# A change to a kernel

A Trainium2 kernel in Tile. Each change is traced through the code before it is run; then its result is given, and at the end why.

## The inputs

From the reference program:

~~~python
kernel_name = 'mk_seq_postln_d1_jaxref_r4_21fde0'
_drawn_inputs = setup_inputs
def setup_inputs(seed: int=0):
    np.random.seed(seed)
    _w = jnp.asarray
    def _L0_attn_setup():
        import jax, jax.numpy as jnp
        import numpy as np
        D_MODEL = 512
        NUM_HEADS = 16
        HEAD_DIM = D_MODEL // NUM_HEADS
        def _rotary(x, head_dim):
            T = x.shape[-2]
            pos = jnp.arange(T, dtype=jnp.float32)[:, None]
            dim = jnp.arange(head_dim // 2, dtype=jnp.float32)[None, :]
            angle = pos * (1.0 / jnp.power(10000.0, 2.0 * dim / head_dim))
            cos = jnp.cos(angle)
            sin = jnp.sin(angle)
            x1 = x[..., :head_dim // 2]
            x2 = x[..., head_dim // 2:]
            return jnp.concatenate([x1 * cos - x2 * sin, x2 * cos + x1 * sin], axis=-1)
        key = jax.random.key(seed)
        ks = jax.random.split(key, 9)
        B, T, D, H, HD = (2, 512, D_MODEL, NUM_HEADS, HEAD_DIM)
        s = 1.0 / np.sqrt(D)
        return {'x': jax.random.normal(ks[0], (B, T, D), jnp.float32), 'Wq': jax.random.normal(ks[1], (D, D), jnp.float32) * s, 'bq': jnp.zeros((D,), jnp.float32), 'Wk': jax.random.normal(ks[2], (D, HD), jnp.float32) * s, 'bk': jnp.zeros((HD,), jnp.float32), 'Wv': jax.random.normal(ks[3], (D, HD), jnp.float32) * s, 'bv': jnp.zeros((HD,), jnp.float32), 'Wo': jax.random.normal(ks[4], (D, D), jnp.float32) * s, 'bo': jnp.zeros((D,), jnp.float32)}
    _L0_attn_in = _L0_attn_setup()
    def _L0_ffn_setup():
        import jax, jax.numpy as jnp
        import numpy as np
        EPS = 1e-08
        def _quantize(w):
            gamma = jnp.mean(jnp.abs(w))
            return jnp.clip(jnp.round(w / (gamma + EPS)), -1.0, 1.0)
        def _bitlinear(x, w):
            return jnp.matmul(x, _quantize(w).T)
        key = jax.random.key(seed)
        k1, k2, k3, k4 = jax.random.split(key, 4)
        d, h = (512, 1408)
        x = jax.random.normal(k1, (4, 512, d), dtype=jnp.float32)
        w1 = jax.random.normal(k2, (h, d), dtype=jnp.float32)
        w2 = jax.random.normal(k3, (h, d), dtype=jnp.float32)
        w3 = jax.random.normal(k4, (d, h), dtype=jnp.float32)
        return {'x': x, 'w1': w1, 'w2': w2, 'w3': w3}
    _L0_ffn_in = _L0_ffn_setup()
    _d = {'L0_attn_x': _L0_attn_in['x'], 'L0_attn_Wq': _L0_attn_in['Wq'], 'L0_attn_bq': _L0_attn_in['bq'], 'L0_attn_Wk': _L0_attn_in['Wk'], 'L0_attn_bk': _L0_attn_in['bk'], 'L0_attn_Wv': _L0_attn_in['Wv'], 'L0_attn_bv': _L0_attn_in['bv'], 'L0_attn_Wo': _L0_attn_in['Wo'], 'L0_attn_bo': _L0_attn_in['bo'], 'L0_ffn_w1': _L0_ffn_in['w1'], 'L0_ffn_w2': _L0_ffn_in['w2'], 'L0_ffn_w3': _L0_ffn_in['w3']}
    _x0 = _d['L0_attn_x']
    _d['L0_attn_x'] = jax.random.normal(jax.random.fold_in(jax.random.key(seed), 1), (4, 512, 512), dtype=_x0.dtype)
    del _x0
    return _d
def setup_inputs(seed=0):
    import zlib
    import numpy as np
    out = dict(_drawn_inputs(seed))
    spreads = {'L0_attn_bq': (0.0, 0.553),
     'L0_attn_bk': (0.0, 0.764),
     'L0_attn_bv': (0.0, 0.1),
     'L0_attn_bo': (0.0, 0.1)}
    factors = {}
    for name, (base, spread) in spreads.items():
        noise = np.random.default_rng([zlib.crc32(name.encode()), seed]).standard_normal(out[name].shape)
        drawn = base * np.exp(spread * noise) if base else spread * noise
        out[name] = jnp.asarray(drawn.astype(out[name].dtype))
    for name, factor in factors.items():
        out[name] = (out[name] * factor).astype(out[name].dtype)
    return out
~~~

## The kernel

This version passes the check below.

~~~python
from contextlib import ExitStack
import concourse.bass as bass
import concourse.tile as tile
from concourse import mybir
from concourse.bass import ts
from concourse.masks import make_identity
from concourse._compat import with_exitstack
F32 = mybir.dt.float32
F32R = mybir.dt.float32r
BF16 = mybir.dt.bfloat16
I32 = mybir.dt.int32
AF = mybir.ActivationFunctionType
ALU = mybir.AluOpType
AX = mybir.AxisListType
PSUM = bass.MemoryType.PSUM
DRAM = bass.MemoryType.DRAM
P = 128
HD = 32
HALF = HD // 2
LN_EPS = 1e-5
Q_EPS = 1e-8
@with_exitstack
def postln_block(
    ctx: ExitStack,
    tc: tile.TileContext,
    x: bass.AP,
    xT: bass.AP,
    wq: bass.AP,
    bq: bass.AP,
    wkv: bass.AP,
    bkv: bass.AP,
    wo: bass.AP,
    bo: bass.AP,
    wf: bass.AP,
    cos: bass.AP,
    sin: bass.AP,
    out: bass.AP,
):
    nc = tc.nc
    B, T, D = x.shape
    NC = D // P
    NT = T // P
    NF = wf.shape[1]
    NG = P // HD
    SCALE = 1.0 / float(HD) ** 0.5
    W = 512
    WARM = 24
    const = ctx.enter_context(tc.tile_pool(name="const", bufs=1))
    small = ctx.enter_context(tc.tile_pool(name="small", bufs=2))
    work = ctx.enter_context(tc.tile_pool(name="work", bufs=2))
    xp = ctx.enter_context(tc.tile_pool(name="xp", bufs=8))
    hp = ctx.enter_context(tc.tile_pool(name="hp", bufs=8))
    wp = ctx.enter_context(tc.tile_pool(name="wp", bufs=4))
    esp = ctx.enter_context(tc.tile_pool(name="esp", bufs=6))
    dram = ctx.enter_context(tc.tile_pool(name="dram", bufs=1, space=DRAM))
    ps_sc = ctx.enter_context(tc.tile_pool(name="ps_sc", bufs=2, space=PSUM))
    ps_acc = ctx.enter_context(tc.tile_pool(name="ps_acc", bufs=1, space=PSUM))
    ps_mm = ctx.enter_context(tc.tile_pool(name="ps_mm", bufs=2, space=PSUM))
    pin = tc.keep_in_program_order
    class InOrder:
        def __init__(self, engine):
            self.engine = engine
        def __getattr__(self, name):
            return lambda *args, **kw: pin(getattr(self.engine, name)(*args, **kw))
    act, dve, pool = InOrder(nc.scalar), InOrder(nc.vector), InOrder(nc.gpsimd)
    def mm(out, lhsT, rhs, start, stop):
        pin(nc.tensor.matmul(out, lhsT=lhsT, rhs=rhs, start=start, stop=stop))
    def move(out, in_):
        pin(nc.sync.dma_start(out=out, in_=in_))
    def transpose(out, in_, identity):
        pin(nc.tensor.transpose(out, in_, identity))
    ident = const.tile([P, P], F32, name="ident")
    make_identity(nc, ident)
    ones = const.tile([P, P], F32, name="ones")
    pool.memset(ones, 1.0)
    ones_r = const.tile([P, P], F32R, name="ones_r")
    pool.memset(ones_r.bitcast(F32), 1.0)
    eps_t = const.tile([P, 1], F32, name="eps_t")
    pool.memset(eps_t, LN_EPS)
    eps_q = const.tile([P, 1], F32, name="eps_q")
    pool.memset(eps_q, Q_EPS)
    wkv_sb = hp.tile([P, NC, P], F32, tag="h", name="wkv_sb")
    wq_sb = [hp.tile([P, NC, P], F32, tag="h", name="wq_sb") for _ in range(NC)]
    cos_sb = hp.tile([P, T], F32, tag="h", name="cos_sb")
    sin_sb = hp.tile([P, T], F32, tag="h", name="sin_sb")
    wo_sb = const.tile([P, NC, D], F32, name="wo_sb")
    bq_sb = const.tile([P, 2 * NC], F32, name="bq_sb")
    bkv_sb = const.tile([P, 2], F32, name="bkv_sb")
    bo_sb = const.tile([P, D], F32, name="bo_sb")
    class Batch:
        def __init__(self):
            self.transposed = -1
            self.projected = False
            self.negm, self.mx, self.ctxT, self.xT = {}, {}, {}, []
            self.qd, self.q = {}, {}
            self.done = 0
    batches = [Batch() for _ in range(B)]
    chunks = iter([(b, c) for b in range(B) for c in range(NC)])
    def load_xT(n):
        for _ in range(n):
            b, c = next(chunks, (None, None))
            if b is not None:
                batches[b].xT.append(work.tile([P, T], F32, tag="xT", name="xT", bufs=6))
                move(batches[b].xT[c], xT[b, :, c, :])
    move(bkv_sb, bkv)
    move(bq_sb, bq)
    move(wkv_sb, wkv)
    load_xT(NC)
    move(wq_sb[0], wq[:, 0])
    move(cos_sb, cos)
    move(sin_sb, sin)
    for c in range(1, NC):
        move(wq_sb[c], wq[:, c])
    load_xT(2)
    spare = esp.tile([P, 2, T], F32, tag="es", name="spare")
    for c in range(2):
        next(chunks)
        batches[1].xT.append(spare[:, c, :])
        move(spare[:, c, :], xT[1, :, 2 + c, :])
    warm = small.tile([P, 1], F32, tag="row", name="warm")
    act.activation(warm, ones[:, 0:1], AF.Exp)
    warm = ps_mm.tile([P, P], F32, tag="mm", name="warm")
    for _ in range(WARM):
        mm(warm, ones, ones, True, True)
    kept = [[dram.tile([P, W], F32R, name=f"w{m}_{f}") for f in range(NF)] for m in range(3)]
    def quantized():
        order = ((0, False), (1, False), (0, True), (2, False), (1, True), (2, True))
        jobs = [(m, last, f) for m, last in order for f in range(NF)]
        means = {}
        for n, (m, last) in enumerate(order):
            if not last:
                for k, step in ((2, 0), (6, 1), (10, 2)):
                    means[(n + 1) * NF + k] = (m, step)
        raws, part, row, pg, hi, waiting = {}, {}, {}, {}, {}, []
        def load(k):
            if k < len(jobs):
                m, _, f = jobs[k]
                tag, bufs = ("wd", 5) if k % 2 else ("wg", 4)
                raws[k] = wp.tile([P, W], F32, tag=tag, name="raw", bufs=bufs)
                pool.dma_start(out=raws[k], in_=wf[m, f])
        def mean(m, step):
            if step == 0:
                row[m] = small.tile([P, 1], F32, tag="row", name="row")
                dve.tensor_reduce(row[m], part[m], AX.X, ALU.add)
            elif step == 1:
                pg[m] = ps_mm.tile([P, 1], F32, tag="mm", name="pg")
                mm(pg[m], ones, row[m], True, True)
                gamma = small.tile([P, 1], F32, tag="gamma", name="gamma")
                act.activation(gamma, pg[m], AF.Identity, scale=1.0 / (NF * W * P), bias=eps_q)
                row[m] = gamma
            else:
                hi[m] = small.tile([P, 1], F32, tag="hi", name="hi")
                act.mul(hi[m], row[m], 0.5)
        AHEAD = 4
        for k in range(AHEAD):
            load(k)
        for k, (m, last, f) in enumerate(jobs):
            load(k + AHEAD)
            if k in means:
                mean(*means[k])
            raw = raws.pop(k)
            if not last:
                if f == 0:
                    part[m] = small.tile([P, NF], F32, tag="part", name="part", bufs=3)
                junk = work.tile([P, W], BF16, tag="th", name="junk")
                act.activation(junk, raw, AF.Abs, accum_out=part[m][:, f : f + 1])
            else:
                if now > PER:
                    sgn = ps_acc.tile([P, W], F32, tag="den", name="sgn")
                else:
                    sgn = work.tile([P, W], BF16, tag="th", name="sgn")
                act.activation(sgn, raw, AF.Sign, bias=hi[m])
                dve.scalar_tensor_tensor(raw, raw, hi[m], sgn, ALU.is_gt, ALU.min)
                waiting.append((kept[m][f], raw))
            if len(waiting) > 2 or k + 1 == len(jobs):
                for w, q in waiting[: 1 if k + 1 < len(jobs) else 3]:
                    pool.dma_start(out=w.bitcast(F32), in_=q)
                del waiting[:1]
            yield
    swap = [(i + HALF) % HD for i in range(HD)]
    def halves(head, tail, whole):
        act.copy(head, whole)
        pool.tensor_tensor(tail, whole, head.bitcast(F32), ALU.subtract)
    def turn(outs, ps, bias, turned, n, apart):
        a = work.tile([P, T], F32, tag="rot_c", name="a")
        if apart:
            r = work.tile([P, T], F32, tag="rot_a", name="r", bufs=1)
            act.activation(r[0:n], ps[0:n], AF.Identity, bias=bias[0:n])
        dve.scalar_tensor_tensor(a[0:n], ps[0:n], bias[0:n], cos_sb[0:n], ALU.add, ALU.mult)
        if apart:
            yield
            w = work.tile([P, T], F32, tag="rot_b", name="w", bufs=1)
            dve.stream_shuffle(w[0:n], r[0:n], swap)
            dve.tensor_tensor(w[0:n], w[0:n], sin_sb[0:n], ALU.mult)
        else:
            w = ps
            dve.stream_shuffle(ps[0:n], ps[0:n], swap)
            dve.scalar_tensor_tensor(ps[0:n], ps[0:n], turned[0:n], sin_sb[0:n], ALU.add, ALU.mult)
        for out, rows in outs:
            engine = pool if apart and out.shape[0] == HD else dve
            engine.tensor_tensor(out, a[rows], w[rows], ALU.add)
        yield
    def project_in(b):
        s = batches[b]
        n = P - HD
        while now < NC * NT * (b - 2):
            yield 0
        pk = ps_mm.tile([P, T], F32, tag="mm", name="pk")
        for c in range(NC):
            mm(pk, wkv_sb[:, c, :], s.xT[c], c == 0, c == NC - 1)
            if c == 1:
                yield -1.8
        kv = work.tile([P, T], F32, tag="kv", name="kv", bufs=1)
        act.activation(kv[n:P], pk[n:P], AF.Identity, bias=bkv_sb[n:P, 0:1])
        s.kT = work.tile([P, T], F32, tag="kT", name="kT", bufs=3)
        rotation = turn(
            [(s.kT[0:n], slice(0, n)), (s.kT[n:P], slice(0, HD))],
            pk, bkv_sb[:, 0:1], bkv_sb[:, 1:2], n, now < 0,
        )
        next(rotation)
        yield 1.8
        next(rotation, None)
        if b > 0:
            late.append((slot + 2, split_k(b)))
        for c in range(NC):
            while b + 1 == B and c + 2 >= NC and not batches[0].projected:
                yield 0
            pq = ps_mm.tile([P, T], F32, tag="mm", name="pq")
            for d in range(NC):
                mm(pq, wq_sb[c][:, d, :], s.xT[d], d == 0, d == NC - 1)
                if d == 1:
                    yield -1.8
            if b == 0:
                if c == 0:
                    room = work.tile([P, NC, T], F32, tag="y0", name="room", bufs=1)
                q = s.q[c] = room[:, c, :]
            else:
                q = work.tile([P, T], F32, tag="q", name="q")
            rotation = turn(
                [(q, slice(0, P))], pq, bq_sb[:, c : c + 1], bq_sb[:, NC + c : NC + c + 1], P, now < 0
            )
            next(rotation)
            if c == 0:
                pv = ps_mm.tile([P, NT, HD], F32, tag="mm", name="pv")
                for t in range(NT):
                    transpose(pv[:, t, :], kv[n:P, ts(t, P)], ident[n:P, n:P])
                s.v = work.tile([P, NT, HD], F32, tag="v", name="v", bufs=3)
                act.copy(s.v, pv)
            yield 1.8
            next(rotation, None)
            if b > 0:
                late.append((slot + 1, store_q(b, c, q)))
            s.done = c + 1
        load_xT(NC if b == 0 else 2)
    def split_k(b):
        s = batches[b]
        s.kr = work.tile([P, T], F32R, tag="kr", name="kr", bufs=3)
        act.copy(s.kr, s.kT)
        low = slice(P // 2, P)
        pool.tensor_tensor(s.kr[low], s.kT[low], s.kr[low].bitcast(F32), ALU.subtract)
        yield
    def store_q(b, c, q):
        q2 = work.tile([P, 2, T], F32R, tag="q2", name="q2")
        halves(q2[:, 0, :], q2[:, 1, :], q)
        yield
        whole = dram.tile([P, T], F32, tag="qw", name="qw", bufs=B * NC)
        parts = dram.tile([NG, 2, HD, T], F32R, tag="qp", name="qp", bufs=B * NC)
        move(whole, q)
        for i in range(NG):
            move(
                parts[i].rearrange("n r t -> r n t").bitcast(F32), q2[ts(i, HD)].bitcast(F32)
            )
        batches[b].qd[c] = (whole, parts)
        yield
    def load_q(b, c):
        q = batches[b].q[c] = work.tile([P, T], F32, tag="qT", name="qT", bufs=3)
        move(q, batches[b].qd[c][0])
    def load_head(b, c, i):
        q = work.tile([P, T], F32R, tag="qr", name="qr", bufs=5)
        for n in range(2):
            move(
                q[ts(n, P // 2)].bitcast(F32),
                batches[b].qd[c][1][i].rearrange("n r t -> (n r) t").bitcast(F32),
            )
        return q
    def row_maxima(b, c, t, j):
        s = batches[b]
        if t == 0 and j == 0:
            s.mx[c] = small.tile([P, NG, NT], F32, tag="mx", name="mx")
        ps = ps_sc.tile([P, 2, T], F32, tag="sc", name="pmax")
        for i in range(2):
            rows = ts(2 * j + i, HD)
            mm(ps[:, i, :], s.q[c][rows, ts(t, P)], s.kT[rows, :], True, True)
        dve.tensor_reduce(s.mx[c][:, 2 * j : 2 * j + 2, t], ps, AX.X, ALU.max)
    def maximum(b, c, i, chunks, q):
        s = batches[b]
        if i == 0 and chunks[0] == 0:
            s.mx[c] = small.tile([P, NG, NT], F32, tag="mx", name="mx")
        if len(chunks) == 1:
            ps = ps_acc.tile([P, 1, T], F32, tag="den", name="pmax")
        else:
            ps = ps_sc.tile([P, 2, T], F32, tag="sc", name="pmax")
        for n, t in enumerate(chunks):
            mm(ps[:, n, :], q[:, ts(t, P)], s.kr, True, True)
        dve.tensor_reduce(s.mx[c][:, i, chunks[0] : chunks[-1] + 1], ps, AX.X, ALU.max)
    def spread(b, c):
        s = batches[b]
        pm = ps_mm.tile([NG * NT, P], F32, tag="mm", name="pm")
        transpose(pm, s.mx[c].rearrange("p i t -> p (i t)"), ident)
        m = small.tile([NG * NT, 2, P], F32R, tag="m", name="m")
        mH, mL = m[:, 0, :], m[:, 1, :]
        act.mul(mH, pm, -1.0)
        dve.scalar_tensor_tensor(mL, pm, -1.0, mH.bitcast(F32), ALU.mult, ALU.subtract)
        s.negm[c] = work.tile([P, T], F32R, tag="negm", name="negm", bufs=3)
        yield
        rows = dram.tile([2, NG, T], F32, tag="rows", name="rows", bufs=3)
        move(rows.rearrange("n i (t k) -> (i t) n k", k=P), m.bitcast(F32))
        yield
        for n in range(2):
            move(s.negm[c].bitcast(F32).rearrange("(i r) k -> i r k", r=HD)[:, n], rows[n])
        yield
    def scores(b, c, t):
        s = batches[b]
        pss = []
        for j in range(2):
            ps = ps_sc.tile([P, 2, T], F32, tag="sc", name="ps")
            pss.append(ps)
            for i in range(2):
                rows = ts(2 * j + i, HD)
                mm(ps[:, i, :], s.kT[rows, ts(t, P)], s.q[c][rows, :], True, False)
        for j, ps in enumerate(pss):
            for i in range(2):
                rows = slice(HD * (2 * j + i), HD * (2 * j + i) + 2)
                mm(ps[:, i, :], ones_r[rows, :], s.negm[c][rows, :], False, True)
        es = []
        for j, ps in enumerate(pss):
            e = esp.tile([P, 2, T], F32, tag="es", name="es")
            act.activation(e, ps, AF.Exp, scale=SCALE)
            es.append(e)
        if b > 0:
            if t == 0:
                s.first = es
            elif t == 1:
                s.total = [work.tile([P, 2, T], F32, tag=f"total{j}", name="total", bufs=1) for j in range(2)]
                for j in range(2):
                    for i in range(2):
                        pool.tensor_tensor(
                            s.total[j][:, i, :], s.first[j][:, i, :], es[j][:, i, :], ALU.add
                        )
            else:
                for j in range(2):
                    for i in range(2):
                        pool.tensor_tensor(
                            s.total[j][:, i, :], s.total[j][:, i, :], es[j][:, i, :], ALU.add
                        )
        return es
    def columns(out, left, right, start, stop):
        for i in range(NG):
            mm(out[ts(i, HD), :], left, right[i // 2][:, i % 2, :], start, stop)
    def weigh(b, c, t, es):
        s = batches[b]
        if t == 0:
            s.acc = ps_acc.tile([P, T], F32, tag="acc", name="acc")
            s.ctxT[c] = work.tile([P, T], F32, tag="ctxT", name="ctxT", bufs=6)
        columns(s.acc, s.v[:, t, :], es, t == 0, t == NT - 1)
        if t == NT - 1:
            act.copy(s.ctxT[c], s.acc)
    def count(b, c, t, es):
        s = batches[b]
        if t == 0:
            s.den = ps_acc.tile([P, T], F32, tag="den", name="den")
        columns(s.den, ones[:, 0:HD], es, t == 0, t == NT - 1)
    def normalize(b, c):
        s = batches[b]
        if b > 0:
            s.den = ps_acc.tile([P, T], F32, tag="den", name="den")
            columns(s.den, ones[:, 0:HD], s.total, True, True)
        sums = work.tile([P, T], F32, tag="sums", name="sums", bufs=1)
        act.copy(sums, s.den)
        yield
        flat = [dram.tile([NG, T], F32, tag=f"flat{i}", name="flat", bufs=3) for i in range(2)]
        move(flat[0], sums.rearrange("(i r) k -> i r k", r=HD)[:, 0])
        yield
        few = small.tile([P, NG * T // P], F32, tag="few", name="few")
        move(few, flat[0].rearrange("i (r j) -> (i r) j", r=HD))
        yield
        if c + 1 < NC:
            yield
        dve.reciprocal(few, few)
        move(flat[1].rearrange("i (r j) -> (i r) j", r=HD), few)
        yield
        rden = work.tile([P, T], F32, tag="rden", name="rden", bufs=1)
        for i in range(NG):
            move(rden[ts(i, HD), :], flat[1][i].partition_broadcast(HD))
        yield
        if c + 1 < NC:
            yield
        pool.tensor_tensor(s.ctxT[c], s.ctxT[c], rden, ALU.mult)
        yield
    def layernorm(hs, mv, root=False):
        n = len(hs)
        v, y, a, shift = (
            small.tile([P, NT], F32, tag=f"ln{k}", name="ln")[:, 0:n] for k in range(4)
        )
        if root:
            act.activation(v, mv[:, :, 1], AF.Sqrt, bias=eps_t)
            dve.reciprocal(y, v)
            dve.scalar_tensor_tensor(shift, mv[:, :, 0], -1.0, y, ALU.mult, ALU.mult)
        else:
            pool.tensor_scalar(v, mv[:, :, 1], LN_EPS, None, ALU.add)
            pool.tensor_scalar(
                y.bitcast(I32), v.bitcast(I32), -0.5, float(0x5F3759DF), ALU.mult, ALU.add
            )
            for _ in range(3):
                pool.tensor_tensor(a, y, y, ALU.mult)
                pool.tensor_tensor(a, a, v, ALU.mult)
                pool.tensor_scalar(a, a, -0.5, 1.5, ALU.mult, ALU.add)
                pool.tensor_tensor(y, y, a, ALU.mult)
            pool.tensor_tensor(shift, mv[:, :, 0], y, ALU.mult)
            pool.tensor_scalar(shift, shift, -1.0, None, ALU.mult)
        yield
        for t, h in enumerate(hs):
            if t % 2 == 0:
                yield
            act.activation(h, h, AF.Identity, bias=shift[:, t : t + 1], scale=y[:, t : t + 1])
        yield
    def stats(h, mv, t):
        st = small.tile([P, 6], F32, tag="st", name="st", bufs=4)
        dve.bn_stats(st, h)
        dve.bn_aggr(mv[:, t, :], st)
    def load_x(b):
        batches[b].x = []
        for t in range(NT):
            xt = xp.tile([P, D], F32, tag="x", name="xt")
            move(xt, x[b, ts(t, P), :])
            batches[b].x.append(xt)
        yield
        for xt in batches[b].x:
            pool.tensor_tensor(xt, xt, bo_sb, ALU.add)
            yield
    def split(head, tail, whole):
        act.copy(head, whole)
        dve.tensor_tensor(tail, whole, head.bitcast(F32), ALU.subtract)
    def load_weight(m, f):
        tag, bufs = ("wd", 5) if m == 2 else ("wg", 4)
        w = wp.tile([P, W], F32R, tag=tag, name=tag, bufs=bufs)
        move(w.bitcast(F32), kept[m][f].bitcast(F32))
        return w
    def project_out(b):
        s = batches[b]
        s.transposed = 0
        mv = small.tile([P, NT, 2], F32, tag="mv", name="mv")
        for t in range(NT):
            po = ps_mm.tile([P, D], F32, tag="mm", name="po")
            for c in range(NC):
                mm(po, s.ctxT[c][:, ts(t, P)], wo_sb[:, c, :], c == 0, c == NC - 1)
                if c == 1:
                    yield -1.8
            dve.tensor_tensor(s.x[t], s.x[t], po, ALU.add)
            stats(s.x[t], mv, t)
            if t == NT - 1:
                late.append((slot + 1, layernorm(s.x, mv)))
                ready = slot + 5
                s.projected = True
            yield 1.8
        while slot < ready or (b and not batches[b - 1].y_done):
            yield 0
        s.w = [load_weight(m, 0) for m in range(2)] + [load_weight(0, 1)]
        s.y = [work.tile([P, NC, T], F32R, tag=f"y{i}", name=f"y{i}", bufs=1) for i in range(2)]
        s.y_done = False
        for t in range(NT):
            pt = ps_mm.tile([P, NC, P], F32, tag="mm", name="pt")
            for c in range(NC):
                transpose(pt[:, c, :], s.x[t][:, ts(c, P)], ident)
            y = [half[:, :, ts(t, P)] for half in s.y]
            split(*y, pt)
            s.transposed = t + 1
            yield 0.9
        fill.add(feed_forward(b))
    def feed_forward(b):
        s = batches[b]
        mv = small.tile([P, NT, 2], F32, tag="mv2", name="mv2")
        after = [(m, f) for f in range(NF) for m in range(2)][3:]
        short = NF % 4 if b + 1 == B else 0
        ends = sorted({0, NF, *range(short, NF, 4)})
        parts = [range(*pair) for pair in zip(ends, ends[1:])]
        w3 = [[] for _ in parts]
        th = {}
        def product(k, m):
            w = s.w.pop(0).rearrange("p (c m) -> p c m", c=NC)
            if after:
                s.w.append(load_weight(*after.pop(0)))
            if len(w3[k]) < len(parts[k]):
                w3[k].append(load_weight(2, parts[k][len(w3[k])]))
            g = ps_mm.tile([P, T], F32, tag="mm", name="gu")
            for c in range(NC):
                for i, part in enumerate(s.y):
                    mm(g, w[:, c, :], part[:, c, :], c == 0 and i == 0, c == NC - 1 and i == 1)
            return g
        def gate(k, f):
            th[f] = work.tile([P, T], F32, tag="th", name="th")
            act.activation(th[f], product(k, 0), AF.Tanh, scale=0.5)
            if b + 1 == B and f + 1 == NF:
                root = small.tile([P, 1], F32, tag="row", name="root")
                act.activation(root, eps_t, AF.Sqrt)
        for k, fs in enumerate(parts):
            h = []
            for f in fs:
                if f not in th:
                    gate(k, f)
                    yield 1.9
                up = product(k, 1)
                hw = work.tile([P, T], F32, tag="hw", name="hw")
                dve.scalar_tensor_tensor(hw, th[f], 1.0, up, ALU.add, ALU.mult)
                s.y_done = f == NF - 1
                h.append([hp.tile([P, T], F32R, tag="h", name=f"h{i}") for i in range(2)])
                if f == fs[-1]:
                    act.copy(h[-1][0], hw)
                yield 1.9
                if f < fs[-1]:
                    act.copy(h[-1][0], hw)
                dve.tensor_tensor(h[-1][1], hw, h[-1][0].bitcast(F32), ALU.subtract)
            if fs[-1] + 1 < NF:
                gate(k + 1, fs[-1] + 1)
                yield 1.9
            ahead = NT // 2 if fs[-1] + 1 == NF else 1
            for some in [range(ahead)] + [(t,) for t in range(ahead, NT)]:
                while fs[-1] + 1 == NF and b + 1 < B and 0 <= batches[b + 1].transposed <= some[-1]:
                    yield 0
                pos = {t: ps_mm.tile([P, D], F32, tag="mm", name="po") for t in some}
                last = len(fs) - 1
                for t, n in [(t, n) for t in some for n in range(last)] + [(t, last) for t in some]:
                    for i in range(2):
                        mm(
                            pos[t],
                            h[n][i][:, ts(t, P)],
                            w3[k][n],
                            n == 0 and i == 0,
                            n == last and i == 1,
                        )
                for t in some:
                    dve.scalar_tensor_tensor(s.x[t], pos[t], 0.5, s.x[t], ALU.mult, ALU.add)
                    if fs[-1] + 1 < NF:
                        continue
                    stats(s.x[t], mv, t)
                    if b + 1 == B:
                        for done in range(max(t - 1, 0), t if t + 1 < NT else NT):
                            for _ in layernorm(s.x[done : done + 1], mv[:, done : done + 1, :], True):
                                pass
                            late.append((slot + 1, store(b, done)))
                    elif t == NT - 1:
                        late.append((slot + 1, layernorm(s.x, mv)))
                yield 0.24 * 2 * len(fs) * len(some)
        if b + 1 < B:
            for t in range(NT):
                late.append((slot + 6, store(b, t)))
    def store(b, t):
        move(out[b, ts(t, P), :], batches[b].x[t])
        yield
    class Fill:
        def __init__(self):
            self.gens, self.urgent, self.due, self.turn, self.open = [], [], 0.0, True, None
        def add(self, gen):
            self.gens.append(gen)
        def next_of(self, gens):
            while gens:
                length = next(gens[0], None)
                if length is not None:
                    self.open = gens if length < 0 else None
                    return abs(length)
                gens.pop(0)
            return None
        def one(self):
            if self.open is not None:
                return self.next_of(self.open)
            kinds = (self.urgent, self.gens) if self.turn else (self.gens, self.urgent)
            for gens in kinds:
                length = self.next_of(gens)
                if length:
                    self.turn = gens is self.gens
                    return length
            return 0
        def draw(self, us, least=False):
            self.due += us
            while least or self.due > 0.9:
                least = False
                length = self.one()
                if not length:
                    self.due = 0.0
                    break
                self.due -= length
    fill = Fill()
    weights = quantized()
    def quantize(n):
        for _ in range(n):
            next(weights, None)
    steps = [(b, c, t) for b in range(B) for c in range(NC) for t in range(NT)]
    PER = NC * NT
    LEAD = 7
    late = []
    slot = 0
    now = -1
    heads = {}
    HEADS = 3
    def due():
        nonlocal slot
        slot += 1
        for entry in list(late):
            if slot >= entry[0] and next(entry[1], "end") == "end":
                late.remove(entry)
    def ask(k):
        for n in range(PER + len(heads), min(k + 1, len(steps))):
            b, c, i = steps[n]
            if c not in batches[b].qd:
                break
            heads[n] = load_head(b, c, i)
    def find_maxima(k, *chunks):
        if k >= len(steps):
            return
        b, c, i = steps[k]
        if chunks[0] == 0:
            ask(k + HEADS)
            while batches[b].done <= c or (b and k not in heads):
                if batches[b].done <= c:
                    fill.one()
                else:
                    due()
                    ask(k)
        if b == 0:
            row_maxima(b, c, i, chunks[0] // 2)
        else:
            maximum(b, c, i, chunks, heads[k])
        if i == NG - 1 and chunks[-1] == NT - 1:
            late.insert(0, (slot + (1 if now < 0 else 2), spread(b, c)))
    def feed(b):
        fill.urgent.append(project_out(b))
        yield
    fill.add(project_in(0))
    for b in range(1, B):
        fill.add(project_in(b))
    for _ in range(6):
        fill.one()
    for n in range(LEAD):
        find_maxima(n, 0, 1)
        fill.draw(0.9)
        find_maxima(n, 2, 3)
        fill.draw(0.9)
        due()
        if n == 0:
            move(wo_sb, wo.rearrange("(c p) m -> p c m", p=P))
            move(bo_sb, bo.partition_broadcast(P))
        quantize(3)
    last = None
    for n, (b, c, t) in enumerate(steps):
        now = n
        pace = (1.8, 3.8, 4.8, 4.6)[b]
        if t == 1 and PER <= n + NT - 1 < len(steps):
            load_q(*steps[n + NT - 1][:2])
        es = scores(b, c, t)
        if last is not None:
            weigh(*last)
        if last is not None and last[0] == 0:
            count(*last)
        last = (b, c, t, es)
        if t == NT - 1:
            begin = slot + 3
            late.append((begin, normalize(b, c)))
            if c == NC - 1:
                late.append((begin + 7, feed(b)))
                late.append((slot + 6, load_x(b)))
        if batches[-1].done < NC:
            find_maxima(n + LEAD, 0, 1)
            due()
            find_maxima(n + LEAD, 2, 3)
            quantize(1)
            fill.draw(pace)
            quantize(1 if b == 0 or n % 3 == 0 else 0)
        else:
            find_maxima(n + LEAD, 0)
            fill.draw(0.4 * pace)
            find_maxima(n + LEAD, 1, 2)
            due()
            fill.draw(0.3 * pace, True)
            find_maxima(n + LEAD, 3)
            fill.draw(0.3 * pace)
        due()
    weigh(*last)
    while fill.gens or fill.urgent or late:
        fill.draw(3.0)
        due()
def kernel(
    L0_attn_x, L0_attn_Wq, L0_attn_bq, L0_attn_Wk, L0_attn_bk, L0_attn_Wv, L0_attn_bv,
    L0_attn_Wo, L0_attn_bo, L0_ffn_w1, L0_ffn_w2, L0_ffn_w3,
):
    import numpy as np
    import concourse.bacc as bacc
    from concourse.bass_utils import run_bass_kernel_spmd
    f32 = np.float32
    B, T, D = L0_attn_x.shape
    F = L0_ffn_w1.shape[0]
    NC, NF = D // P, F // P
    pos = np.arange(T, dtype=f32)[:, None]
    dim = np.arange(HALF, dtype=f32)[None, :]
    angle = pos * (f32(1.0) / np.power(f32(10000.0), f32(2.0) * dim / f32(HD)))
    c, s = np.cos(angle).T, np.sin(angle).T
    cos = np.tile(np.concatenate([c, c]), (P // HD, 1))
    sin = np.tile(np.concatenate([-s, s]), (P // HD, 1))
    def tiles(w):
        return np.asarray(w).reshape(NF, P, NC, P).transpose(0, 3, 2, 1).reshape(NF, P, D)
    wk, wv = np.asarray(L0_attn_Wk), np.asarray(L0_attn_Wv)
    bk, bv = np.asarray(L0_attn_bk), np.asarray(L0_attn_bv)
    bkv = np.concatenate([bk, bk, bk, bv])[:, None]
    bq = np.asarray(L0_attn_bq).reshape(-1, P).T
    def swapped(a):
        return a.reshape(P // HD, 2, HALF, -1)[:, ::-1].reshape(a.shape)
    ins = {
        "x": L0_attn_x,
        "xT": np.asarray(L0_attn_x).reshape(B, T, NC, P).transpose(0, 3, 2, 1),
        "wq": np.asarray(L0_attn_Wq).reshape(NC, P, NC, P).transpose(1, 2, 0, 3),
        "bq": np.concatenate([bq, swapped(bq)], axis=1),
        "wkv": np.concatenate([wk, wk, wk, wv], axis=1).reshape(NC, P, P).transpose(1, 0, 2),
        "bkv": np.concatenate([bkv, swapped(bkv)], axis=1),
        "wo": L0_attn_Wo,
        "bo": L0_attn_bo,
        "wf": np.stack(
            [tiles(L0_ffn_w1), tiles(L0_ffn_w2), np.asarray(L0_ffn_w3).T.reshape(NF, P, D)]
        ),
        "cos": cos,
        "sin": sin,
    }
    nc = bacc.Bacc("TRN2", target_bir_lowering=False, num_devices=1)
    arrays, args = {}, []
    for name, a in ins.items():
        a = np.ascontiguousarray(a)
        arrays[f"in_{name}"] = a
        args.append(
            nc.dram_tensor(f"in_{name}", a.shape, mybir.dt.from_np(a.dtype), kind="ExternalInput").ap()
        )
    args.append(nc.dram_tensor("out_0", L0_attn_x.shape, F32, kind="ExternalOutput").ap())
    with tile.TileContext(nc) as tc:
        postln_block(tc, *args)
    r = run_bass_kernel_spmd(nc, [arrays], core_ids=[0])
    return r.results[0]["out_0"]
~~~

## The check

Each version is built for the chip and then run in the instruction-level simulator with its race detector on. The run must end, and the outputs must be finite and agree with the reference within bounds. A version can fail by a data race, a semaphore race, a deadlock, NaN or inf, wrong values, a read of memory that it has not written, or a refusal by the build. The simulator fills memory that was never written with NaN and refuses most reads of bytes that still belong to an earlier tile. Tile gives a tile its slot at its first write; tiles of one tag take their slots in the order in which the code first writes them, while other ready work may be reordered; a deadlock over slots is found when the kernel is built.

## Change 1, to the kernel above

~~~diff
--- before.py
+++ after.py
@@ -249,7 +249,7 @@
             yield 1.8
             next(rotation, None)
             if b > 0:
-                late.append((slot + 1, store_q(b, c, q)))
+                (late if now < 0 else middle).append((slot + 1, store_q(b, c, q)))
             s.done = c + 1
         load_xT(NC if b == 0 else 2)
     def split_k(b):
@@ -524,8 +524,8 @@
                 gate(k + 1, fs[-1] + 1)
                 yield 1.9
             ahead = NT // 2 if fs[-1] + 1 == NF else 1
-            for some in [range(ahead)] + [(t,) for t in range(ahead, NT)]:
-                while fs[-1] + 1 == NF and b + 1 < B and 0 <= batches[b + 1].transposed <= some[-1]:
+            for turn, some in enumerate([range(ahead)] + [(t,) for t in range(ahead, NT)]):
+                while fs[-1] + 1 == NF and b + 1 < B and 0 <= batches[b + 1].transposed <= turn:
                     yield 0
                 pos = {t: ps_mm.tile([P, D], F32, tag="mm", name="po") for t in some}
                 last = len(fs) - 1
@@ -598,6 +598,7 @@
     PER = NC * NT
     LEAD = 7
     late = []
+    middle = []
     slot = 0
     now = -1
     heads = {}
@@ -608,6 +609,9 @@
         for entry in list(late):
             if slot >= entry[0] and next(entry[1], "end") == "end":
                 late.remove(entry)
+    def begin_middle():
+        late.extend(middle)
+        middle.clear()
     def ask(k):
         for n in range(PER + len(heads), min(k + 1, len(steps))):
             b, c, i = steps[n]
@@ -624,6 +628,7 @@
                 if batches[b].done <= c:
                     fill.one()
                 else:
+                    begin_middle()
                     due()
                     ask(k)
         if b == 0:
@@ -670,6 +675,7 @@
                 late.append((slot + 6, load_x(b)))
         if batches[-1].done < NC:
             find_maxima(n + LEAD, 0, 1)
+            begin_middle()
             due()
             find_maxima(n + LEAD, 2, 3)
             quantize(1)
@@ -679,6 +685,7 @@
             find_maxima(n + LEAD, 0)
             fill.draw(0.4 * pace)
             find_maxima(n + LEAD, 1, 2)
+            begin_middle()
             due()
             fill.draw(0.3 * pace, True)
             find_maxima(n + LEAD, 3)
~~~

### Trace

1. Hunks in order.
 - `project_in`: `store_q` entries made with `now >= 0` go to `middle` instead of `late`. This concerns tags "q" and "q2" (2 slots each), the act, pool and sync queues, and DRAM tiles "qw" and "qp".
 - `feed_forward`: the last-part guard compares `transposed` with the loop index `turn` (0, 1, 2) instead of `some[-1]` (1, 2, 3). This concerns tag "mm" (2 banks), `s.x` and tag "h".
 - New list `middle` and function `begin_middle`, which moves its entries into `late`.
 - `begin_middle()` is called before `due()` in the wait loop of `find_maxima` and before the mid-step `due()` of both branches of the main loop.

2. Names first. `middle = []` stands beside `late = []`, before the first `fill.one()`, so the closure finds it. `begin_middle` only mutates lists and needs no `nonlocal`. `for turn, some` makes `turn` local to `feed_forward`. The function `turn(...)` is called only in `project_in`, and `self.turn` is an attribute, so nothing is shadowed that is used.

3. What the delay does. Before, a `store_q` appended in the draw of step n ran `halves` at the end `due` of n and its moves at the mid `due` of n+1. Now `halves` runs at the mid `due` of n+1 and the moves run at the end `due` of n+1, after the draw of n+1. The question is whether q(c+2) can be first written in that draw, before the last readers of q(c) are emitted. A DVE write would then wait on a later sync move, and a cycle could form through `normalize`, which has a reciprocal followed by a move. This needs the actual schedule.

4. Lead-in. Six `fill.one()` calls emit pk, c0 and c1 of batch 0. Two draws of 0.9 then give one 1.8 piece per lead step, since `self.due > 0.9` is false at 0.9. Steps 0 to 3 finish c2 and c3. Step 4 resumes, ends batch 0 and does the first half of pk of batch 1, step 5 the second half, and step 6 the first half of c0. The slot is 7 afterwards. In main step n, the mid `due` has slot 8+2n and the end `due` 9+2n.

5. Main steps 0 to 15, pace 1.8, one piece each. With `now >= 0`, `turn` writes q in the second piece, and the store is appended in the following piece.
 - q(1,0) is written at n=0 and its store appended at n=1; halves at n=2 mid, moves at n=2 end.
 - q(1,1) is written at n=2 and q(1,2) at n=4. The latter needs the slot of q(1,0), whose moves were emitted at n=2.
 - q(1,3) is written at n=6; the moves of q(1,1) came at n=4 end.
 - Batch 2: pk at n=7 and 8, then q(2,0) at n=10, q(2,1) at n=12, q(2,2) at n=14, with stores appended one step later.
 Every slot predecessor is finished at least one step earlier.

6. Pace 3.8 from n=16 is the denser part.
 - n=16: q(2,3) is written; it needs q(2,1), whose moves came at n=14 end. Then store(2,3) is appended and pk of batch 3 begins; remainder 0.2. The moves of store(2,2), appended at n=15, come at n=16 end.
 - n=17: pk second half and c0 first half; remainder 0.4.
 - n=18: q(3,0) is written; it needs q(2,2), moved at n=16 end. Store(3,0) is appended; remainder 0.6.
 - n=19: q(3,1) is written; it needs q(2,3), halves and moves in n=17. Store(3,1) is appended, and c=2 then yields 0 until `batches[0].projected`.
 - The `feed(0)` entry is due at slot 37+3+7=47, the end of n=19. `project_out(0)` takes n=20 to 23 and sets `projected` at n=23.
 - n=24: q(3,2) is written; it needs q(3,0), moved at n=19 end. n=25: q(3,3) is written; it needs q(3,1), moved at n=20 end.
 The suspected early write never occurs on this schedule; the pause at `while b + 1 == B and c + 2 >= NC` supplies the slack where it would be tightest.

7. Tag "q2". Each store takes its slot at `halves`. Store(3,3) takes one at n=26 mid; store(3,1) emitted its last move at n=20 end, and store(3,2) at n=25 end. Two slots suffice.

8. The last entry. Store(3,3) enters `middle` in the draw of n=25, when `done` becomes 4. Step 26 takes the `else` branch, which has its own `begin_middle()`. Nothing is stranded in `middle` at the final `while`.

9. Readers of `qd`. `load_q` first runs at n=13 for (1,0), stored at n=2. `ask` at n=9 has k=16 and loads heads 16 to 19, and all four chunks of batch 1 are stored by n=8 end. Batch 2 heads are first asked for around n=22 to 25, with its stores complete by n=17. Batch 3 comes well after n=26. `break` on a missing c is therefore no more frequent than before, and the head order on sync stands. The DRAM read after write is ordered by the framework through the tile.

10. Quantization depends on the branch condition `batches[-1].done < NC`. Calls number 21 in the lead, 32 in steps 0 to 15, and 10+3 in steps 16 to 25: 66, equal to 6 × 11 jobs. The change moves no `done`, so all `kept` tiles are written before `load_weight` begins at n=26 or later.

11. The guard. With `ahead = 2`, the thresholds were transposed ≥ 2, 3, 4 and are now ≥ 1, 2, 3. Does a down projection rely on the stricter form? `pos` uses `s.x` of batch b, while the transposes read `s.x` of b+1, which are different tiles. Each `pt` is consumed by `split` in its own piece, and each `pos` by `scalar_tensor_tensor` in its own piece. Neither leaves an "mm" bank unread across a yield, so the two-bank first piece finds predecessors whose readers are already emitted. Each group starts with `start` in its own bank, matching the Trainium skill's account that a first matmul clears the written-bits of its whole bank.

12. Other tiles there. `y` has one slot, but `project_out(b+1)` waits for `batches[b - 1].y_done`, set after the last up product. Tags "h" and "wd" are next written by `feed_forward(b+1)`, which sits behind `feed_forward(b)` in `gens`.

13. x slots: `load_x(b+2)` on sync must follow `store(b)`, or the in-order queue would block itself. The weaker guard lets `feed_forward(b)` proceed earlier, never held longer, so its stores move earlier. A hang by mutual zero yields is excluded too: `y_done` is set before the guard is reached, so the transposes can advance.

14. Weighing: the riskiest new access is the first write of q(c+2) against the later `move(whole, q)`. The schedule keeps them at least one step apart, closed by the pacing in `fill.draw(pace)` and the `projected` wait. The guard is a pacing condition with data ordering elsewhere. The forecast is a pass, with a remaining doubt over a slot cycle in the tight late part.

Verdict before the run: it passes the check (chance of passing: 89 in 100).

### Result

The version deadlocked.

~~~text
DeadlockException: Deadlock detected!
Tile xt_5071 (needed by I-5072, InstDMACopy from kernel.py::69) is waiting for a slot of tag 'x' of pool 'xp' (bufs=8); all of that tag's slots are held by xt_2731, xt_2733, xt_2735, xt_2737, xt_3998, xt_4000, xt_4002, xt_4004.
If the tiles on a line above must be live at the same time, raise bufs= for their tag or give some of them another tag.
  line 747, in kernel: with tile.TileContext(nc) as tc:
~~~

## Trying a fix

`xt_5071` waits while two batches hold all eight "x" slots; recounted, most likely batch 3 behind batches 1 and 2. The guard `<= turn` lets `feed_forward(0)` finish before the last transpose piece of `project_out(1)`. At n=45 `one` then finds `gens` empty, next ends `project_out(1)`, which adds `feed_forward(1)` too late; it returns 0, and `draw` discards 2.32. `feed_forward(1)` therefore ends in the first draw of n=63, at slot 133, putting its stores at 139. `load_x(3)`, entered earlier that step, is also due at 139 and stands ahead in `late`. Its `move` precedes the stores that free its slots on the ordered sync queue. A repair must order `load_x(b)` after the stores of b-2; gating it there keeps both retimings and ends reliance on slot numbers.

~~~diff
--- before.py
+++ after.py
@@ -92,4 +92,5 @@
             self.transposed = -1
             self.projected = False
+            self.stored = 0
             self.negm, self.mx, self.ctxT, self.xT = {}, {}, {}, []
             self.qd, self.q = {}, {}
@@ -430,4 +431,6 @@
         dve.bn_aggr(mv[:, t, :], st)
     def load_x(b):
+        while b > 1 and batches[b - 2].stored < NT:
+            yield
         batches[b].x = []
         for t in range(NT):
@@ -557,4 +560,5 @@
     def store(b, t):
         move(out[b, ts(t, P), :], batches[b].x[t])
+        batches[b].stored += 1
         yield
     class Fill:
~~~

At slot 139 `load_x(3)` yields, the four stores of batch 1 are emitted, and the loads follow at 140, with additions at 141 to 144. `feed(3)` enters at 143, so `batches[3].x` exists before `project_out(3)` uses it, and each bias addition precedes its statistics. `load_x(2)` is not delayed. The new risk is a load arriving too late for the projection; three slots remain. A hidden fault in the shifted tail is the larger doubt. Chance of passing: 88 in 100.

The patched version passed the check.

The pass confirms that gating `load_x(b)` on the stores of b-2 removes the slot wait. It does not confirm the counted steps and slots, and the patched version was not run on a chip. The patch cures the fault and keeps both retimings; it gives up one slot of lead for `load_x(3)`. Two places remain to mend: `one` still returns 0 at the handover, and `project_out` reads `s.x` without checking that `load_x` has run.

## Why change 1 failed

The deciding rule comes from the code: `move` keeps sync in program order, so a load emitted before the stores that free its slots can never be overtaken by them.

Before the change, only pacing kept that order. With `<= some[-1]`, the last transpose piece of `project_out(1)` came before the last group of `feed_forward(0)`. `urgent` then ended first, `feed_forward(1)` was queued in time, and by the count batch 1's stores went out at slot 138.

On a chip. The build stops while the instructions are being ordered, so no program exists and nothing reaches a chip.

The trace in hindsight. Step 13 named the needed order, stores before `load_x(b+2)`, and closed it with "never held longer". It looked only at the generator whose guard was loosened. Its conclusion "so its stores move earlier" is false for batch 1: by the count they move from slot 138 to slot 139. It assumed that no pacing budget is discarded and did not run `one` and `draw` through the handover. Nor did it put slot numbers on the stores and loads. The patched version states that order in `load_x` itself.

The last sentence of step 12 is false for the same reason: it says `feed_forward(b+1)` sits behind `feed_forward(b)` in `gens`, but under the new guard the older one is popped at the handover from batch 0 to batch 1 before the newer one is added.

Step 14 took `q` for the riskiest access, and its sentence that the guard is a pacing condition with data ordering elsewhere is false: nothing but pacing was there to put the stores ahead of `load_x`, and in the failing version it did not.

Step 9 is wrong about when heads load, though its conclusion holds. `find_maxima` calls `ask(k + HEADS)`, so head 16 is loaded at n=6 and heads 17 to 19 at n=7 to 9, still after chunk (1,0) was stored at n=2.

To carry over. When a change loosens a guard between two generators that share a pacing budget, run the scheduler through the handover, including the call in which one ends and queues its successor. Then compare the slot numbers of in-order loads with those of the stores that free their buffers.
